# A change to a kernel

A Trainium2 kernel in raw Bass. Each change is traced through the code before it is run; then its result is given, and at the end why.

## The inputs

The reference program's inputs, by name, type and shape:

~~~text
L0_attn_x: float32 [4, 1024, 128]
L0_attn_Wq: float32 [2, 128, 128]
L0_attn_Wk: float32 [128, 128]
L0_attn_Wv: float32 [128, 128]
L0_attn_Wo: float32 [128, 256]
L0_ffn_wg1: float32 [128, 32]
L0_ffn_bg1: float32 [32]
L0_ffn_wg2: float32 [32, 40]
L0_ffn_bg2: float32 [40]
L0_ffn_We: float32 [20, 128, 128]
L0_ffn_be: float32 [20, 128]
L1_attn_W_in: float32 [384, 128]
L1_attn_W_out: float32 [128, 128]
L1_attn_ln_g: float32 [128]
L1_attn_ln_b: float32 [128]
L1_ffn_w1: float32 [4, 128, 512]
L1_ffn_b1: float32 [4, 512]
L1_ffn_w2: float32 [4, 512, 128]
L1_ffn_b2: float32 [4, 128]
L1_ffn_wr: float32 [128, 4]
L1_ffn_br: float32 [4]
L2_attn_q_w: float32 [128, 128]
L2_attn_q_b: float32 [128]
L2_attn_k_w: float32 [128, 128]
L2_attn_k_b: float32 [128]
L2_attn_v_w: float32 [128, 128]
L2_attn_v_b: float32 [128]
L2_attn_out_w: float32 [128, 128]
L2_attn_out_b: float32 [128]
L2_attn_rel_emb: float32 [32, 16]
L2_attn_grep_w: float32 [8, 8]
L2_attn_grep_b: float32 [8]
L2_attn_grep_a: float32 [16]
L2_ffn_w_q: float32 [2048, 128]
L2_ffn_keys: float32 [8, 32, 2, 128]
L2_ffn_expert_down: float32 [1024, 128]
L2_ffn_expert_up: float32 [1024, 128]
L2_ffn_norm_w: float32 [128]
L3_attn_A: float32 [64, 64]
L3_attn_Bm: float32 [128, 64]
L3_attn_W_imp: float32 [128, 64]
L3_attn_W_router: float32 [64, 128]
L3_attn_compress: float32 [64, 128, 128]
L3_attn_K: float32 [4096, 128]
L3_attn_V: float32 [4096, 128]
L3_ffn_gate_w: float32 [8, 128]
L3_ffn_expert_bias: float32 [8]
L3_ffn_w_up: float32 [8, 176, 128]
L3_ffn_w_down: float32 [8, 128, 176]
L3_ffn_shared_w_up: float32 [176, 128]
L3_ffn_shared_w_down: float32 [128, 176]
~~~

## The kernel

This version passes the check below. Parts that the changes do not touch are left out, as marked.

~~~python
from contextlib import ExitStack
import concourse.bass as bass
from concourse import mybir
import numpy as np
F32 = mybir.dt.float32
BF16 = mybir.dt.bfloat16
U32 = mybir.dt.uint32
ALU = mybir.AluOpType
ACT = mybir.ActivationFunctionType
AX = mybir.AxisListType
P = 128
B = 4
# ... lines 13 to 16 left out
PER_HALF = HALF // P
LN_EPS = 1e-5
class Event:
    def __init__(self, room, name, per, unit=1, ahead=False):
        self.sem, self.per, self.unit, self.ahead = room.sem(name), per, unit, int(ahead)
# ... lines 22 to 62 left out
class Steps:
    def __init__(self, eng, sem):
        self.eng, self.sem, self.n = eng, sem, 0
    def do(self, instruction):
        self.n += 1
        return instruction.then_inc(self.sem, 1)
# ... lines 69 to 71 left out
    def link(self, instruction):
        self.do(instruction)
        self.settle()
# ... lines 75 to 90 left out
    def sb(self, name, shape, dtype=F32):
        return self.ctx.enter_context(self.nc.sbuf_tensor(f"{self.stage}_{name}", shape, dtype))
    def psum(self, name, shape, dtype=F32):
        return self.ctx.enter_context(self.nc.psum_tensor(f"{self.stage}_{name}", shape, dtype))
    def sem(self, name):
        sem = self.nc.alloc_semaphore(f"{self.stage}_{name}")
        self.sems.append(sem)
        return sem
# ... lines 99 to 106 left out
        self.c, self.at = c, {n: room.sb(n, list(c[n].shape)) for n in c}
# ... lines 108 to 126 left out
def norm_stats(steps, dve, r, stats, moments):
    n = r.shape[1]
    for i in range(n):
        steps.do(dve.bn_stats(stats[:, i, :], r[:, i, :]))
    steps.settle()
    for i in range(n):
        last = dve.bn_aggr(moments[:, i, :], stats[:, i, :])
        if i + 1 < n:
            steps.do(last)
    return last
def norm_apply(dve, out, r, moments, rstd):
    for i in range(r.shape[1]):
        last = dve.tensor_scalar(out[:, i, :], r[:, i, :], moments[:, i, 0:1], rstd[:, i:i + 1],
                                 ALU.subtract, ALU.mult)
    return last
def rsqrt_on_pool(steps, pool, out, value, plus_eps, eps, power):
    steps.link(pool.tensor_tensor(plus_eps, value, eps, ALU.add))
    return pool.tensor_tensor(out, plus_eps, power, ALU.pow)
# ... lines 145 to 152 left out
def causal_attention_stage(nc, x_in, x_out, c, next_weights, next_x):
    HEADS = 2
    UNITS = TILES
    PAIRS = [(u + 2) // 2 for u in range(UNITS)]
    with ExitStack() as ctx:
# ... lines 158 to 164 left out
        power = m.sb("power", [P, 1]); eps = m.sb("eps", [P, 1])
# ... lines 166 to 177 left out
        stats = m.sb("stats", [P, 1, 6]); moments = m.sb("moments", [P, 2, 2])
        plus_eps = m.sb("plus_eps", [P, 2]); rstd = m.sb("rstd", [P, 2])
# ... lines 180 to 183 left out
        consts = m.event("consts", 0, 16); tables_in = m.event("tables_in", 0, 16); built = m.sem("built"); passed = m.sem("passed")
# ... lines 185 to 197 left out
        moments_ready = m.event("moments_ready", UNITS)
        rstd_ready = m.event("rstd_ready", UNITS)
        y_ready = m.event("y_ready", 1)
# ... lines 201 to 206 left out
        def _(sp):
# ... lines 208 to 213 left out
            def next_batch(b, following):
# ... lines 215 to 218 left out
                sp.wait_ge(y_ready.sem, y_ready.value(b, 1))
# ... lines 220 to 231 left out
        def _(pool):
            steps = Steps(pool, pool_steps)
            pool.memset(power[:], -0.5).then_inc(built, 1)
            pool.memset(eps[:], LN_EPS).then_inc(built, 1)
            pool.wait_ge(consts.sem, 16 * len(loads))
            pool.tensor_copy(ident_b[:], ident[:]).then_inc(built, 1)
            pool.tensor_copy(mask_b[:], mask_f[:]).then_inc(built, 1)
            pool.wait_ge(built, 4)
            with pool.Fori(0, B) as b:
# ... lines 241 to 247 left out
                for u in range(UNITS):
                    s = u % 2
                    pool.wait_ge(moments_ready.sem, moments_ready.value(b, u + 1))
                    rsqrt_on_pool(steps, pool, rstd[:, s:s + 1], moments[:, s, 1:2],
                                                plus_eps[:, s:s + 1], eps[:], power[:]).then_inc(rstd_ready.sem, rstd_ready.unit)
# ... lines 253 to 289 left out
        def _(dve):
            steps = Steps(dve, dve_steps)
            dve.wait_ge(tables_in.sem, 16 * len(tables))
            with dve.Fori(0, B) as b:
# ... lines 294 to 316 left out
                def residual(u):
# ... lines 318 to 328 left out
                    norm_stats(steps, dve, r[:, s:s + 1, :], stats[:, :, :], moments[:, s:s + 1, :]).then_inc(moments_ready.sem, moments_ready.unit)
                def normalise(u):
                    s = u % 2
                    dve.wait_ge(rstd_ready.sem, rstd_ready.value(b, u + 1))
                    return norm_apply(dve, y[:, u:u + 1, :], r[:, s:s + 1, :], moments[:, s:s + 1, :], rstd[:, s:s + 1])
                maxes(0)
                dve.wait_ge(x_res_in.sem, x_res_in.value(b, 1))
                for u in range(UNITS):
# ... lines 337 to 344 left out
                    if u >= 3:
                        steps.do(normalise(u - 3))
                keep_output(UNITS - 1)
                residual(UNITS - 2)
                steps.do(normalise(UNITS - 3))
                residual(UNITS - 1)
                steps.do(normalise(UNITS - 2))
                steps.settle()
                normalise(UNITS - 1).then_inc(y_ready.sem, y_ready.unit)
                steps.restart()
        @block.tensor
        def _(pe):
            pe.wait_ge(consts.sem, 16 * len(loads))
            pe.wait_ge(built, 4)
# ... lines 359 to 432 left out
def gated_experts_and_linear_attention_stage(nc, x_in, x_out, fetched, first_x, c, next_weights, next_x):
# ... lines 434 to 446 left out
    with ExitStack() as ctx:
        m = Room(ctx, nc, "ml")
        wg1, bg1, wg2, we, be, ident = (fetched.at[n] for n in ("wg1", "bg1", "wg2", "we", "be", "ident"))
        power = m.sb("power", [P, 2 * TILES]); eps = m.sb("eps", [P, PER_HALF]); eps_l2 = m.sb("eps_l2", [P, 2 * TILES])
# ... lines 451 to 458 left out
        moments = m.sb("moments", [P, 2, 2]); plus_eps = m.sb("plus_eps", [P, 2])
        rstd = m.sb("rstd", [P, 2])
# ... lines 461 to 466 left out
        minus_mean = m.sb("minus_mean", [P, 2]); mid_offset = m.sb("mid_offset", [P, 2, 2]); minus_one = m.sb("minus_one", [P, 2])
# ... lines 468 to 480 left out
        built = m.sem("built"); consts = m.sem("consts")
# ... lines 482 to 487 left out
        moments_ready, rstd_ready, mid_ready = (m.sem(n) for n in ("moments_ready", "rstd_ready", "mid_ready"))
        mid_moments_ready, mid_offset_ready, xn_ready, doubled, kv_ready, inv_ready = (
            m.sem(n) for n in ("mid_moments_ready", "mid_offset_ready", "xn_ready", "doubled", "kv_ready", "inv_ready"))
        w_sum_ready, r2_ready, moments2_ready, rstd2_ready, y_ready = (
            m.sem(n) for n in ("w_sum_ready", "r2_ready", "moments2_ready", "rstd2_ready", "y_ready"))
# ... lines 493 to 495 left out
        def after(eng, sem, count):
            if count > 0:
                eng.wait_ge(sem, count)
# ... lines 499 to 509 left out
        def fills_of_A():
            fills = [("xT", 0, g) for g in range(HALVES)] + [("hT", 0, g) for g in range(HALVES)]
            fills += [("gT", 0, g) for g in range(HALVES)]
            for w in range(SLOTS):
                b, k = divmod(w, PER_BATCH)
# ... lines 515 to 529 left out
        def outs_of(w):
            b, k = divmod(w, PER_BATCH)
# ... lines 532 to 536 left out
        def fills_of_V():
            fills = [("logits", 0)]
            for w in range(SLOTS):
                b, k = divmod(w, PER_BATCH)
# ... lines 541 to 554 left out
        def tiles_of(w):
            b, k = divmod(w, PER_BATCH)
# ... lines 557 to 559 left out
        def half_of(g):
            return slice(g * PER_HALF, (g + 1) * PER_HALF)
        EARLY_TILES, LATE_TILES = slice(0, TILES - 2), slice(TILES - 2, TILES)
        def rotate(eng, steps, w):
# ... lines 564 to 573 left out
            for i, t in enumerate(tiles):
                steps.do(eng.tensor_tensor(turned[:, i, 0, :].rearrange("p (a n) -> p a n", a=2), rotating[:, i],
                                           cos[:, t, :].rearrange("p (a n) -> p a n", a=2), ALU.mult))
            steps.link(eng.tensor_tensor(turned[:, :, 1, :], own[:, :, 2 * P:2 * P + 2 * ROT], sin[:, tiles[0]:tiles[1] + 1, :], ALU.mult))
            for i in range(2):
                steps.do(eng.tensor_tensor(rotating[:, i], first[:, i], second[:, i], ALU.add))
            steps.settle()
            eng.tensor_tensor(kv[:, b % 2, tiles[0]:tiles[1] + 1, :], own[:, :, 0:P], own[:, :, 3 * P:4 * P], ALU.mult).then_inc(kv_ready, 1)
        def wait_outs_free(eng, f):
            if f < 0:
                return
            w, rest = divmod(f, 2 * FILLS)
            n, i = divmod(rest, 2)
# ... lines 587 to 592 left out
        def _(sp):
# ... lines 594 to 597 left out
            def store(b, g):
                sp.wait_ge(y_ready, b * HALVES + g + 1)
                sp.dma_start(x_out[b][:, half_of(g), :], y[:, g]).then_inc(stored[g], 16)
# ... lines 601 to 613 left out
        def _(pool):
            steps = Steps(pool, pool_steps)
            pool.memset(power[:], -0.5).then_inc(built, 1)
            pool.memset(eps[:], LN_EPS).then_inc(built, 1)
            pool.memset(eps_l2[:], EPS_L2).then_inc(built, 1)
            pool.memset(minus_one[:], -1.0).then_inc(built, 1)
            pool.wait_ge(built, 5)
# ... lines 621 to 628 left out
            def root(w):
                pool.wait_ge(moments_ready, w + 1)
                rsqrt_on_pool(steps, pool, rstd[:], moments[:, :, 1], plus_eps[:], eps[:, 0:2], power[:, 0:2]).then_inc(rstd_ready, 1)
            def mid_root(w):
# ... lines 633 to 635 left out
                steps.do(pool.tensor_tensor(minus_mean[:], mid_moments[:, w % 2, :, 0], minus_one[:], ALU.mult))
                steps.link(rsqrt_on_pool(steps, pool, mid_rstd[:, w % 2], mid_moments[:, w % 2, :, 1], mid_plus_eps[:],
                                         eps[:, 0:2], power[:, 0:2]))
                pool.tensor_tensor(mid_offset[:, w % 2], minus_mean[:], mid_rstd[:, w % 2], ALU.mult).then_inc(mid_offset_ready, 1)
            def lengths(b, part):
# ... lines 641 to 645 left out
                rsqrt_on_pool(steps, pool, inv[:, b % 2, :, tiles], norms[:, b % 2, :, tiles], plus_eps_l2[:].rearrange(wide, a=2)[:, :, tiles],
                              eps_l2[:].rearrange(wide, a=2)[:, :, tiles], power[:].rearrange(wide, a=2)[:, :, tiles]).then_inc(inv_ready, 1)
            def root2(b, g):
                pool.wait_ge(moments2_ready, b * HALVES + g + 1)
                rsqrt_on_pool(steps, pool, rstd2[:, g], moments2[:, g, :, 1], plus_eps2[:, g], eps[:], power[:, 0:PER_HALF]).then_inc(rstd2_ready, 1)
            for w in range(SLOTS):
                b, k = divmod(w, PER_BATCH)
# ... lines 653 to 670 left out
        def _(act):
# ... lines 672 to 742 left out
            for w in range(SLOTS):
                b, k = divmod(w, PER_BATCH)
# ... lines 745 to 766 left out
        def _(dve):
            steps = Steps(dve, dve_steps)
            dve.memset(hT[H:H + 1, :, :], 1.0).then_inc(built, 1)
            def route(b):
# ... lines 771 to 774 left out
                for t in range(TILES):
                    steps.do(dve.max(best[:, t, :], logits[:, t, :]))
                steps.settle()
                dve.tensor_tensor(shifted[:], logits[:], spread(best[:, :, 0], 2, E), ALU.subtract).then_inc(shifted_ready, 1)
                steps.do(dve.tensor_tensor(chosen[:], logits[:], spread(best[:, :, 1], 2, E), ALU.is_ge))
            def gate(b):
                dve.wait_ge(exps_ready, b + 1)
                steps.link(dve.tensor_reduce(total[:], exps[:], AX.X, ALU.add))
                steps.do(dve.reciprocal(inv_total[:], total[:]))
# ... lines 784 to 814 left out
            def close(w):
                dve.wait_ge(pool_added, w + 1)
                dve.wait_ge(added, ADDED["close", w] - 1)
                after(dve, rstd_ready, w)
                dve.tensor_tensor(r[:, w % 2], r[:, w % 2], scaled[:, w % 2, :, 0, :], ALU.add).then_inc(added, 1)
                dve.wait_ge(added, ADDED["close", w])
                norm_stats(steps, dve, r[:, w % 2], stats[:], moments[:]).then_inc(moments_ready, 1)
            def normalise(w):
                b, tiles = tiles_of(w)
                dve.wait_ge(rstd_ready, w + 1)
                norm_apply(dve, mid[:, b % 2, pair_of(w), :], r[:, w % 2], moments[:], rstd[:]).then_inc(mid_ready, 1)
# ... lines 826 to 833 left out
            def close_out(b, g):
# ... lines 835 to 838 left out
                after(dve, y_ready, (b - 1) * HALVES + g + 1 if b else 0)
# ... lines 840 to 852 left out
            def normalise_out(b, g):
                dve.wait_ge(rstd2_ready, b * HALVES + g + 1)
                after(dve, stored[g], 16 * b)
                norm_apply(dve, y[:, g], r2[:, g], moments2[:, g], rstd2[:, g]).then_inc(y_ready, 1)
            route(0)
            gate(0)
            for w in range(SLOTS):
                b, k = divmod(w, PER_BATCH)
# ... lines 861 to 890 left out
        def _(pe):
# ... lines 892 to 910 left out
            def route(b):
                if b == 0:
                    pe.wait_ge(built, 5)
# ... lines 914 to 975 left out
            for w in range(SLOTS):
                b, k = divmod(w, PER_BATCH)
# ... lines 978 to 1002 left out
def experts_and_across_batches_stage(nc, x_in, x_out, fetched, first_x, c, next_weights, next_x, next_w_sim):
# ... lines 1004 to 1012 left out
    UNITS = TILES
    WORK = UNITS * CHUNKS
    with ExitStack() as ctx:
# ... lines 1016 to 1019 left out
        power = m.sb("power", [P, S]); eps = m.sb("eps", [P, S])
        gelu_b1 = m.sb("gelu_b1", [P, CHUNKS, E])
        idle = m.sb("idle", [E, P]); offset = m.sb("offset", [E, P]); idle_all = m.sb("idle_all", [P, P])
# ... lines 1023 to 1027 left out
        r = m.sb("r", [P, S, P]); stats = m.sb("stats", [P, S, 6]); moments = m.sb("moments", [P, S, 2])
        plus_eps = m.sb("plus_eps", [P, S]); rstd = m.sb("rstd", [P, S])
# ... lines 1030 to 1047 left out
        consts = m.sem("consts"); built = m.sem("built"); cleared = m.sem("cleared")
# ... lines 1049 to 1054 left out
        shifted_ready, exps_ready, gates_ready, began, moments_ready, rstd_ready, y1_ready = (
            m.sem(n) for n in ("shifted_ready", "exps_ready", "gates_ready", "began", "moments_ready", "rstd_ready", "y1_ready"))
        base_ready, gate_ready, biased_ready, exps2_ready, probs_ready, weighed, context_ready = (
            m.sem(n) for n in ("base_ready", "gate_ready", "biased_ready", "exps2_ready", "probs_ready", "weighed", "context_ready"))
        moments2_ready, rstd2_ready, y_ready, handed_on = (
            m.sem(n) for n in ("moments2_ready", "rstd2_ready", "y_ready", "handed_on"))
# ... lines 1061 to 1066 left out
        def after(eng, sem, count):
            if count > 0:
                eng.wait_ge(sem, count)
# ... lines 1070 to 1108 left out
        def _(sp):
# ... lines 1110 to 1114 left out
            def store(t):
                sp.wait_ge(y_ready, t + 1)
# ... lines 1117 to 1129 left out
        def _(pool):
            steps = Steps(pool, pool_steps)
            pool.memset(power[:], -0.5).then_inc(built, 1)
            pool.memset(eps[:], LN_EPS).then_inc(built, 1)
            pool.wait_ge(built, 2)
            pool.wait_ge(consts, 16 * len(loads))
            def root1(t):
                pool.wait_ge(moments_ready, t + 1)
                rsqrt_on_pool(steps, pool, rstd[:], moments[:, :, 1], plus_eps[:], eps[:], power[:]).then_inc(rstd_ready, 1)
# ... lines 1139 to 1143 left out
            def root2(t):
                pool.wait_ge(moments2_ready, t + 1)
                rsqrt_on_pool(steps, pool, rstd2[:], moments2[:, :, 1], plus_eps2[:], eps[:], power[:]).then_inc(rstd2_ready, 1)
# ... lines 1147 to 1154 left out
            def hand_on(t):
                pool.wait_ge(y_ready, t + 1)
# ... lines 1157 to 1228 left out
        def _(dve):
            steps = Steps(dve, dve_steps)
            def route(t):
# ... lines 1232 to 1236 left out
                for s in range(S):
                    steps.do(dve.max(best[:, s, :], logits[:, s, :]))
                steps.settle()
                dve.tensor_tensor(shifted[:], logits[:, :, 0:E], spread(best[:, :, 0], 2, E), ALU.subtract).then_inc(shifted_ready, 1)
                steps.do(dve.tensor_tensor(chosen[:], logits[:, :, 0:E], spread(best[:, :, 1], 2, E), ALU.is_ge))
# ... lines 1242 to 1271 left out
            def close1(t):
                dve.wait_ge(O.free.sem, taken_from_O(t, E - 1))
                norm_stats(steps, dve, r[:], stats[:], moments[:]).then_inc(moments_ready, 1)
            def normalise1(t):
                dve.wait_ge(rstd_ready, t + 1)
                after(dve, base_ready, t)
                norm_apply(dve, y1[:], r[:], moments[:], rstd[:]).then_inc(y1_ready, 1)
# ... lines 1279 to 1285 left out
            def score(t):
                dve.wait_ge(V.free.sem, taken_from_V("qkv", t, S - 1))
                after(dve, context_ready, t)
                for i in range(S):
                    steps.do(dve.tensor_tensor(product[:, i, :].rearrange("p (j n) -> p j n", j=S),
# ... lines 1291 to 1294 left out
            def bias_scores(t):
                dve.wait_ge(gate_ready, t + 1)
                steps.link(dve.tensor_scalar(gate[:], gate[:], 1.0, None, ALU.add))
                steps.do(dve.reciprocal(ga[:], gate[:, :, :, 0]))
# ... lines 1299 to 1321 left out
            def close2(t):
# ... lines 1323 to 1325 left out
                after(dve, y_ready, t)
# ... lines 1327 to 1329 left out
            def normalise2(t):
# ... lines 1331 to 1333 left out
                norm_apply(dve, y[:, t % 2], r2[:], moments2[:], rstd2[:]).then_inc(y_ready, 1)
            def add_idle():
# ... lines 1336 to 1339 left out
                dve.tensor_tensor(offset[:], b2[:], idle[:], ALU.subtract).then_inc(idle_ready, 1)
# ... lines 1341 to 1345 left out
            def prepare_blocks():
# ... lines 1347 to 1349 left out
                steps.do(dve.tensor_scalar(w[:, 0:P], w[:, 0:P], SCALE, None, ALU.mult))
                steps.do(dve.tensor_scalar(bias[:, 0:P], bias[:, 0:P], SCALE, None, ALU.mult))
                steps.do(dve.tensor_reduce(grep_b2[:], grep_b[:].rearrange("p (a e) -> p a e", a=2), AX.X, ALU.add))
# ... lines 1353 to 1363 left out
            steps.do(dve.memset(ones[:], 1.0))
            steps.do(dve.memset(logits[:], -3e38))
            steps.do(dve.memset(gelu_b1[:], 0.0))
# ... lines 1367 to 1412 left out
        def _(pe):
# ... lines 1414 to 1435 left out
            def output(t, n):
                e, k = divmod(n, PER_EXPERT)
# ... lines 1438 to 1454 left out
            def offsets(t):
# ... lines 1456 to 1458 left out
                for s in range(S):
                    ins = pe.matmul(bank[:, s * P:(s + 1) * P], gT[:, t % 2, s * P:(s + 1) * P], offset[:], start=True, stop=True)
# ... lines 1461 to 1495 left out
            def similarities():
# ... lines 1497 to 1500 left out
                for n in range(2 * KEY_HEADS):
                    for upper in range(2):
                        first = place_of_keys(*divmod(n, 2), upper)
# ... lines 1504 to 1508 left out
            for t in range(UNITS + 2):
                for n in range(CHUNKS):
# ... lines 1511 to 1540 left out
                    if LAG <= done < WORK + LAG:
                        output(*divmod(done - LAG, CHUNKS))
def product_keys_stage(nc, x_in, x_out, fetched, first_x, w_sim, next_weights, next_x):
# ... lines 1544 to 1555 left out
    GROUPS = B * HALVES
# ... lines 1557 to 1562 left out
    with ExitStack() as ctx:
        m = Room(ctx, nc, "pk")
        down, up, gain, ident, corners = (fetched.at[n] for n in ("down", "up", "gain", "ident", "corners"))
        power = m.sb("power", [P, TILES]); eps = m.sb("eps", [P, TILES])
# ... lines 1567 to 1571 left out
        plus_eps = m.sb("plus_eps", [P, PER_HALF]); plus_eps_rms = m.sb("plus_eps_rms", [P, TILES])
# ... lines 1573 to 1582 left out
        moments = m.sb("moments", [P, PER_HALF, 2]); rstd = m.sb("rstd", [P, PER_HALF])
# ... lines 1584 to 1588 left out
        built = m.sem("built"); laid = m.sem("laid")
# ... lines 1590 to 1596 left out
        moments_ready, rstd_ready, y_ready = (m.sem(n) for n in ("moments_ready", "rstd_ready", "y_ready"))
        dve_steps, pool_steps = m.sem("dve_steps"), m.sem("pool_steps")
        def after(eng, sem, count):
            if count > 0:
                eng.wait_ge(sem, count)
        def gelus_beside(t):
            if t == 0:
                return []
            g, k = divmod(t + PER_HALF - 1, PER_HALF)
            return [(g, k * PER_TILE + i) for i in range(PER_TILE)] if g < GROUPS else []
# ... lines 1607 to 1629 left out
        def half_of(g):
            return slice(g % HALVES * PER_HALF, (g % HALVES + 1) * PER_HALF)
# ... lines 1632 to 1636 left out
        def _(sp):
# ... lines 1638 to 1640 left out
            def store(g):
                sp.wait_ge(y_ready, g + 1)
                sp.dma_start(x_out[g // HALVES][:, half_of(g), :], y[:, g % 2]).then_inc(stored[g % 2], 16)
            load(1)
            next_weights.load(sp)
            for g in range(GROUPS):
                if g % HALVES == 1 and g // HALVES + 2 < B:
                    load(g // HALVES + 2)
                if g == GROUPS - 1:
# ... lines 1650 to 1653 left out
            for g in range(2):
                sp.wait_ge(stored[g], 16 * GROUPS // 2)
        @block.gpsimd
        def _(pool):
            steps = Steps(pool, pool_steps)
            pool.memset(power[:], -0.5).then_inc(built, 1)
            pool.memset(eps[:], LN_EPS).then_inc(built, 1)
            pool.memset(eps_rms[:], EPS).then_inc(built, 1)
            pool.wait_ge(built, 3)
            def norm(b):
                pool.wait_ge(squared, b + 1)
                rsqrt_on_pool(steps, pool, inv[:], mean_sq[:], plus_eps_rms[:], eps_rms[:], power[:]).then_inc(inv_ready, 1)
            def rsqrt(g):
                pool.wait_ge(moments_ready, g + 1)
                rsqrt_on_pool(steps, pool, rstd[:], moments[:, :, 1], plus_eps[:], eps[:, 0:PER_HALF],
                              power[:, 0:PER_HALF]).then_inc(rstd_ready, 1)
# ... lines 1670 to 1676 left out
            rsqrt(GROUPS - 1)
        @block.scalar
        def _(act):
# ... lines 1680 to 1740 left out
            for t in range(ALL):
                b, at = divmod(t, TILES)
# ... lines 1743 to 1762 left out
        def _(dve):
# ... lines 1764 to 1770 left out
            def tops_of(t, heads):
                dve.wait_ge(A.free.sem, taken_from_A("sims", t, 0))
                for h in heads:
                    for s in range(2):
                        steps.do(dve.max(tops[:, h, s, :], keys_of(sims[:, t % KEPT], h, s)))
# ... lines 1776 to 1783 left out
            def pairs_of(t):
                steps.settle()
                steps.do(dve.tensor_reduce(largest[:], tops[:].rearrange("p h s k -> p h (s k)"), AX.X, ALU.max,
                                           apply_absolute_value=True))
                steps.do(dve.tensor_tensor(pairs[:], spread(tops[:, :, 0, :], 3, TOP),
                                           spread(tops[:, :, 1, :], 2, TOP), ALU.add))
            def best_of(t):
                steps.settle()
                for h in range(HEADS):
                    steps.do(dve.max(best[:, h, :], pairs[:, h].rearrange("p a b -> p (a b)")))
# ... lines 1794 to 1805 left out
            def weigh(t):
                g, at = divmod(t, PER_HALF)
# ... lines 1808 to 1811 left out
            def finish(g):
                dve.wait_ge(up_full, g + 1)
                after(dve, rstd_ready, g)
                dve.tensor_tensor(r[:], to_dve[:].rearrange("p (t d) -> p t d", d=P),
                                  x[g // HALVES % 2][:, half_of(g), :], ALU.add).then_inc(up_free, 1)
                dve.wait_ge(up_free, g + 1)
                norm_stats(steps, dve, r[:], stats[:], moments[:]).then_inc(moments_ready, 1)
            def normalise(g):
                dve.wait_ge(rstd_ready, g + 1)
                after(dve, stored[g % 2], 16 * (g // 2))
                norm_apply(dve, y[:, g % 2], r[:], moments[:], rstd[:]).then_inc(y_ready, 1)
# ... lines 1823 to 1830 left out
            for t in range(ALL):
                b, at = divmod(t, TILES)
# ... lines 1833 to 1863 left out
            finish(GROUPS - 1)
            normalise(GROUPS - 1)
            steps.restart()
        @block.tensor
        def _(pe):
# ... lines 1869 to 1877 left out
            def score(t):
                b, at = divmod(t, TILES)
# ... lines 1880 to 1882 left out
            def transpose_parts(t, s):
                pe.wait_ge(low_ready, t + 1)
                bank = claim_A()
                for n in range(PER_FILL):
                    h, c = divmod(s * PER_FILL + n, FILLS)
# ... lines 1888 to 1892 left out
            def project_down(numbers):
                for g, ch in numbers:
                    b, half = divmod(g, HALVES)
# ... lines 1896 to 1922 left out
            def project_up(t):
                g, i = divmod(t, PER_HALF)
# ... lines 1925 to 1942 left out
            for t in range(ALL):
                b, at = divmod(t, TILES)
# ... lines 1945 to 1960 left out
                        project_down(beside[1:2])
                    add_level(t, h)
                    if h == 0 and t > 0:
                        project_up(t - 1)
            pe.wait_ge(weighed_ready, ALL)
            project_up(ALL - 1)
def top_keys_stage(nc, x_in, x_out, fetched, first_x, c, next_weights, next_x):
    STATE, NEURONS, KEYS, TOP = 64, 64, 4096, 8
    WIDE = 2 * HALF
    CHUNKS = KEYS // WIDE
    HALF_RANK = P // 2
    FIRST, LATER = 16, 8
    RADIX = (FIRST, LATER, LATER)
    CHUNKS_OF = T // FIRST
    SQUEEZES = KEYS // HALF * 2
    ALL = B * TILES
    GROUPS = B * HALVES
    KEPT = 4
    SLOTS = 8
    MIX_LAG = 6
    CLOSE_LAG = 5
    NORM_LAG = 3 * PER_HALF + 2
    KEPT_R = 2 * PER_HALF
    SQRT_WIDTH = float(P) ** 0.5
    with ExitStack() as ctx:
        m = Room(ctx, nc, "tk")
        bmT, a_first, aT_first, w_imp, router, ident = (fetched.at[n] for n in ("bmT", "a", "aT", "w_imp", "router", "ident"))
        powers = [m.sb(f"powers{i}", [STATE, n, STATE]) for i, n in enumerate(RADIX)]; power_T = m.sb("power_T", [STATE, STATE])
        inputs = m.sb("inputs", [P, FIRST, STATE])
# ... lines 1990 to 1997 stand in the diff
        state = m.sb("state", [STATE, B]); state_wide = m.sb("state_wide", [STATE, HALVES, P])
        importance = m.sb("importance", [P, B, TILES]); imp = m.sb("imp", [P, B, TILES])
        pref_max = m.sb("pref_max", [P, B, TILES]); pref_sum = m.sb("pref_sum", [P, B, TILES])
        imp_max = m.sb("imp_max", [P, B]); imp_wide = m.sb("imp_wide", [P, B, P]); imp_sum = m.sb("imp_sum", [P, B])
        share = m.sb("share", [P, B, TILES]); neuron_pair = m.sb("neuron_pair", [P, 2 * B]); neuron = m.sb("neuron", [NEURONS, B])
        neuron_two = m.sb("neuron_two", [P, B]); neuron_sum = m.sb("neuron_sum", [P, B]); both = m.sb("both", [NEURONS, 2, NEURONS])
        squeeze = m.sb("squeeze", [P, B, P])
        scores = m.sb("scores", [P, KEPT, KEYS])
        compress = scores[:, 0:2, :].rearrange("n s (c d) -> n (s c) d", d=P)
        x_all = scores[:, 2, :].rearrange("p (b t d) -> p b t d", b=B, d=P)
        pref = scores[:, 3, 0:B * TILES * NEURONS].rearrange("p (b t n) -> p b t n", b=B, t=TILES)
        squeeze_rows = scores[0:2 * B, 2:4, :].rearrange("n s (c d) -> n (s c) d", d=P)
        best = m.sb("best", [P, SLOTS, TOP]); index = [m.sb(f"index{i}", [P, TOP], U32) for i in range(SLOTS)]
        minus = m.sb("minus", [P, SLOTS, 1]); weight = m.sb("weight", [P, SLOTS, TOP])
        total = m.sb("total", [P, 2 * TILES]); inv = m.sb("inv", [P, KEPT_R])
        r = m.sb("r", [P, KEPT_R, P]); stats = m.sb("stats", [P, KEPT_R, 6])
        moments = m.sb("moments", [P, KEPT_R, 2]); rstd = m.sb("rstd", [P, KEPT_R]); offset = m.sb("offset", [P, KEPT_R])
        y = m.sb("y", [P, TILES, P])
        score_banks = [m.psum(f"to_act{i}", [P, WIDE]) for i in range(2)]
        to_act = [bank[:, i * HALF:(i + 1) * HALF] for bank in score_banks for i in range(2)]
        to_dve = [m.psum(f"to_dve{i}", [P, HALF]) for i in range(4)]
        mix_banks = to_dve
        big = m.event("big", 0, 16); built = m.sem("built")
        x_loaded = [m.event(f"x_loaded{b}", 1, 16) for b in range(B)]; x_again = [m.sem(f"x_again{g}") for g in range(HALVES)]; stored = [m.sem(f"stored{i}") for i in range(2)]
        X = m.ring("X", to_act[0:2], B * HALVES)
        L = m.ring("L", to_act[2:4], B * HALVES)
        CA = m.ring("CA", to_act[0:2], SQUEEZES // 2)
        CD = m.ring("CD", to_dve[0:2], SQUEEZES // 2)
        importance_bank = to_act[2]
        inputs_full, inputs_ready = m.sem("inputs_full"), m.sem("inputs_ready")
        power_full, power_ready = m.sem("power_full"), m.sem("power_ready")
        fold_full, fold_ready = m.sem("fold_full"), m.sem("fold_ready")
        router_ready, importance_full = m.sem("router_ready"), m.sem("importance_full")
        chain_full, chain_ready, exp_ready = m.sem("chain_full"), m.sem("chain_ready"), m.sem("exp_ready")
        squeeze_full, squeeze_ready = m.sem("squeeze_full"), m.sem("squeeze_ready")
        S = m.ring("S", score_banks, 0)
# ... lines 2034 to 2040 stand in the diff
        def made_by(step):
            l, m = STEPS[step]
            new = [(l, i) for i in range(m + 1, 2 * m + 1)]
            if 2 * m < RADIX[l]:
                return new, [], True
            return new[:-1], ([(l + 1, 1)] if l + 1 < len(RADIX) else []), l + 1 < len(RADIX)
        def copies_by(step):
            rows, base, turned = made_by(step)
            return 1 + len(base) + turned
        POWERS_AFTER = [sum(copies_by(s) for s in range(n)) for n in range(len(STEPS) + 1)]
        def after(eng, sem, count):
            if count > 0:
                eng.wait_ge(sem, count)
        def scores_kept(t):
            queries = 1 + min(max(t - 1, 0), B - 1)
            return S.free.value(0, (t + 1) * CHUNKS + queries)
        def query_kept(b):
            return S.free.value(0, b + 1 + (CHUNKS * (b + 1) if b else 0))
        def half_of(g):
            return slice(g % HALVES * PER_HALF, (g % HALVES + 1) * PER_HALF)
        block = m.begin()
        @block.sync
        def _(sp):
            for b in range(1, B):
                sp.dma_start(x_all[:, b], x_in[b]).then_inc(x_loaded[b].sem, x_loaded[b].unit)
            for dst, src in big_loads:
                sp.dma_start(dst, src).then_inc(big.sem, 16)
            next_weights.load(sp)
            def load(g):
                sp.wait_ge(r_ready, (g + 1 - HALVES) * PER_HALF)
                sp.dma_start(x[:, half_of(g)], x_in[g // HALVES][:, half_of(g), :]).then_inc(x_again[g % HALVES], 16)
            def store(g):
                sp.wait_ge(y_ready, (g + 1) * PER_HALF)
                sp.dma_start(x_out[g // HALVES][:, half_of(g), :], y[:, half_of(g), :]).then_inc(stored[g % HALVES], 16)
            for g in range(HALVES, GROUPS + HALVES):
                if g < GROUPS:
                    load(g)
                if g == GROUPS + 1:
                    for i in range(HALVES):
                        sp.wait_ge(stored[i], 16 * (B - 1))
                    sp.dma_start(next_x.x[:], x_out[0]).then_inc(next_x.arrived, 16)
                store(g - HALVES)
            for i in range(HALVES):
                sp.wait_ge(stored[i], 16 * B)
        @block.gpsimd
        def _(pool):
            steps = Steps(pool, pool_steps)
# ... lines 2088 to 2102 stand in the diff
                after(pool, mixed, t + 1 - SLOTS)
                for k in range(TOP):
                    pool.indirect_dma_start(
                        out=values[:, slot, k, :], out_offset=None, in_=c["values"],
                        in_offset=bass.IndirectOffsetOnAxis(ap=index[slot][:, k:k + 1], axis=0)).then_inc(gathered[slot], 16)
            for t in range(ALL + CLOSE_LAG):
                if t < ALL:
                    gather(t)
                g, at = divmod(t - CLOSE_LAG, PER_HALF)
                if g >= 0 and at == PER_HALF - 1:
                    root(g)
        @block.scalar
        def _(act):
            def take_x(b):
                for g in range(HALVES):
                    act.wait_ge(X.full.sem, X.to_take(0))
                    bank = X.take()
                    act.activation(xT[:, b, g * HALF:(g + 1) * HALF], bank[:], ACT.Copy).then_inc(X.free.sem, 1)
            def exponents(b):
                act.wait_ge(L.free.sem, L.free.value(0, (b + 1) * HALVES))
                act.activation(pref[:, b], pref[:, b], ACT.Exp).then_inc(exp_ready, 1)
            take_x(0)
            take_x(1)
            act.wait_ge(inputs_full, 1)
            act.activation(inputs[:, 0:FIRST // 2, :].rearrange("p n s -> p (n s)"), to_dve[2][:], ACT.Copy).then_inc(inputs_ready, 1)
            take_x(2)
            take_x(3)
            for b in range(B):
                exponents(b)
            act.wait_ge(chain_ready, 2)
# ... lines 2133 to 2158 left out
            def normalise(t):
                g, at = divmod(t, PER_HALF)
                own = t % KEPT_R
                if at == 0:
                    act.wait_ge(offset_ready, g + 1)
                    after(act, stored[g % HALVES], 16 * (g // HALVES))
                act.activation(y[:, t % TILES, :], r[:, own, :], ACT.Identity, bias=offset[:, own:own + 1],
                               scale=rstd[:, own:own + 1]).then_inc(y_ready, 1)
# ... lines 2167 to 2187 left out
        def _(dve):
            steps = Steps(dve, dve_steps)
            steps.do(dve.memset(neuron_pair[:], 0.0))
            for l in range(len(RADIX)):
                steps.do(dve.tensor_copy(powers[l][:, 0, :], ident[0:STATE, 0:STATE]))
            for h in range(2):
                steps.do(dve.tensor_copy(both[:, h, :], ident[0:NEURONS, 0:NEURONS]))
# ... lines 2195 to 2214 left out
            def keep_chunks(group):
                dve.wait_ge(fold_full, group + 1)
                dve.tensor_copy(chunk[:, 2 * group:2 * group + 2, :],
                                to_dve[2 + group][0:STATE, 0:2 * CHUNKS_OF].rearrange("s (b c) -> s b c", b=2)).then_inc(fold_ready, 1)
# ... lines 2219 to 2266 left out
            steps.do(dve.reciprocal(imp_sum[:], to_dve[1][:, 0:B]))
# ... lines 2268 to 2271 left out
            steps.do(dve.tensor_tensor(neuron_two[:], to_dve[3][:, 0:B], imp_sum[:], ALU.mult))
# ... lines 2273 to 2277 left out
                dve.tensor_tensor(neuron_pair[own, h * B:(h + 1) * B], neuron_two[own, :], neuron_sum[own, :], ALU.mult).then_inc(chain_ready, 1)
            for n in range(1, SQUEEZES, 2):
                dve.wait_ge(CD.full.sem, CD.to_take(0))
                bank = CD.take()
                dve.tensor_copy(squeeze_rows[:, n * PER_HALF:(n + 1) * PER_HALF, :],
                                bank[0:2 * B, :].rearrange("p (r d) -> p r d", d=P)).then_inc(CD.free.sem, 1)
            dve.wait_ge(squeeze_full, 1)
            for h in range(2):
                dve.tensor_copy(squeeze[:, :, h * NEURONS:(h + 1) * NEURONS],
                                to_act[0][:].rearrange("p (r h b) -> p h b r", h=2, b=B)[:, h]).then_inc(squeeze_ready, 1)
            dve.wait_ge(squeeze_ready, 2)
            steps.restart()
            def select(t):
                slot = t % SLOTS
                dve.wait_ge(S.free.sem, scores_kept(t))
                after(dve, mixed, t + 1 - SLOTS)
                dve.max(best[:, slot, :], scores[:, t % KEPT, :]).then_inc(best_ready, 1)
                dve.wait_ge(best_ready, t + 1)
                dve.max_index(index[slot][:], best[:, slot, :], scores[:, t % KEPT, :]).then_inc(index_ready, 1)
            def close(t):
                g, at = divmod(t, PER_HALF)
                own = t % KEPT_R
                if at == 0:
                    after(dve, x_again[g % HALVES], 16 * (g // HALVES))
                dve.wait_ge(mixed, t + 1)
                dve.wait_ge(weight_ready, t + 1)
                after(dve, y_ready, t + 1 - KEPT_R)
                steps.link(dve.reciprocal(inv[:, own:own + 1], total[:, t % (2 * TILES):t % (2 * TILES) + 1]))
                dve.scalar_tensor_tensor(r[:, own, :], mix_banks[t % len(mix_banks)][:, 0:P], inv[:, own:own + 1],
                                         x[:, t % TILES, :], ALU.mult, ALU.add).then_inc(r_ready, 1)
# ... lines 2308 to 2320 stand in the diff
            pe.wait_ge(fetched.arrived.sem, fetched.all_in)
            def turn(b):
                if b == 0:
                    pe.wait_ge(first_x.arrived, 16)
                else:
                    pe.wait_ge(x_loaded[b].sem, x_loaded[b].value(0, 1))
                source_of = x_all[:, b] if b else x[:]
                for g in range(HALVES):
                    transpose_tiles(pe, X, 0, [source_of[:, g * PER_HALF + i, :] for i in range(PER_HALF)], ident[:])
            def multiply(step):
                l, m = STEPS[step]
                rows, base, turned = made_by(step)
                pe.wait_ge(power_ready, 1 + POWERS_AFTER[step])
                before = aT_first if step == 0 else power_T
                if turned:
                    pe.matmul(to_dve[0][0:STATE, 0:STATE], powers[l][:, m, :], before[:], start=True, stop=True)
                n = len(rows) + len(base)
                pe.matmul(to_dve[1][0:STATE, 0:n * STATE], before[:], powers[l][:, 1:n + 1, :].rearrange("s n e -> s (n e)"),
                          start=True, stop=True).then_inc(power_full, 1)
            def prefer(b, g):
                if L.must_wait(0):
                    pe.wait_ge(L.free.sem, L.to_claim(0))
                bank = L.claim()
                pe.wait_ge(X.free.sem, X.free.value(0, b * HALVES + g + 1))
                for i in range(PER_HALF):
                    t = g * PER_HALF + i
                    ins = pe.matmul(bank[:, i * NEURONS:(i + 1) * NEURONS], xT[:, b, t * P:(t + 1) * P], router[:],
                                    start=True, stop=True)
                ins.then_inc(L.full.sem, 1)
            def input_weights():
# ... lines 2351 to 2354 left out
            def sum_chunks(group):
                pe.wait_ge(inputs_ready, 2)
                pe.wait_ge(X.free.sem, X.free.value(0, (group + 1) * 2 * HALVES))
                moving = xT[:, 2 * group:2 * group + 2, :].rearrange("p b (c j) -> p b c j", j=FIRST)
                out = to_dve[2 + group][0:STATE, 0:2 * CHUNKS_OF].rearrange("s (b c) -> s b c", b=2)
# ... lines 2360 to 2386 left out
            turn(2)
            prefer(1, 1)
            multiply(4)
            sum_chunks(0)
            turn(3)
            prefer(2, 0)
            multiply(5)
            prefer(2, 1)
            multiply(6)
            sum_chunks(1)
            multiply(7)
            prefer(3, 0)
            sum_blocks()
            multiply(8)
            prefer(3, 1)
            multiply(9)
            sum_states()
            pe.wait_ge(fold_ready, 5)
            pe.matmul(to_dve[2][:, 0:B], w_imp[:], state[:], start=True, stop=True).then_inc(fold_full, 1)
            for i in range(HALVES):
                pe.matmul(to_dve[i][:, 0:P], state_wide[:, i, :], w_imp[:], start=True, stop=True).then_inc(fold_full, 1)
            pe.wait_ge(L.free.sem, L.free.value(1, 0))
            pe.wait_ge(router_ready, 1)
            for b in range(2):
                for t in range(TILES):
                    ins = pe.matmul(importance_bank[:, b * TILES + t:b * TILES + t + 1], xT[:, b, t * P:(t + 1) * P], h_proj[:, b:b + 1],
                                    start=True, stop=True)
            ins.then_inc(importance_full, 1)
            pe.wait_ge(chain_ready, 1)
# ... lines 2416 to 2422 stand in the diff
                for t in range(TILES):
                    ins = pe.matmul(to_dve[2][0:NEURONS, b:b + 1], pref[:, b, t, :], share[:, b, t:t + 1], start=t == 0, stop=t == TILES - 1)
            ins.then_inc(chain_full, 1)
            pe.wait_ge(chain_ready, 5)
            pe.matmul(to_dve[3][:, 0:B], both[:].rearrange("n h k -> n (h k)"), neuron[:], start=True, stop=True)
            pe.matmul(to_dve[3][:, B:2 * B], ones[0:NEURONS, :], neuron[:], start=True, stop=True).then_inc(chain_full, 1)
            pe.wait_ge(big.sem, 16 * len(big_loads))
            pe.wait_ge(chain_ready, 7)
            for n in range(SQUEEZES):
                ring = CD if n % 2 else CA
                if ring.must_wait(0):
                    pe.wait_ge(ring.free.sem, ring.to_claim(0))
                bank = ring.claim()
                pe.matmul(bank[0:2 * B, :], neuron_pair[:],
                          compress[:, n * PER_HALF:(n + 1) * PER_HALF, :].rearrange("p r d -> p (r d)"),
                          start=True, stop=True).then_inc(ring.full.sem, 1)
            pe.wait_ge(CA.free.sem, CA.free.value(1, 0))
            pe.wait_ge(CD.free.sem, CD.free.value(1, 0))
            for n in range(HALF_RANK):
                ins = pe.transpose(to_act[0][:, n * 2 * B:(n + 1) * 2 * B], squeeze_rows[:, n, :], ident[0:2 * B, 0:2 * B])
            ins.then_inc(squeeze_full, 1)
            pe.wait_ge(squeeze_ready, 2)
            def project_q(n):
                if S.must_wait(0):
                    pe.wait_ge(S.free.sem, S.to_claim(0))
                bank = S.claim()
                for g in range(HALVES):
                    half = slice(g * HALF, (g + 1) * HALF)
                    ins = pe.matmul(bank[:, half], squeeze[:, n, :], xT[:, n, half], start=True, stop=True)
                ins.then_inc(S.full.sem, 1)
            project_q(0)
            def mix(t):
                slot = t % SLOTS
                pe.wait_ge(scaled, t + 1)
                after(pe, r_ready, t + 1 - len(mix_banks))
# ... lines 2458 to 2461 left out
            for t in range(ALL):
                b, at = divmod(t, TILES)
# ... lines 2464 to 2481 left out
def routed_experts_stage(nc, x_in, x_out, fetched, first_x):
# ... lines 2483 to 2486 left out
    UNITS = HALVES * PAIRS
# ... lines 2488 to 2492 left out
    with ExitStack() as ctx:
# ... lines 2494 to 2500 left out
        power = m.sb("power", [P, PER_HALF]); eps = m.sb("eps", [P, PER_HALF]); plus_eps = m.sb("plus_eps", [P, PER_HALF])
# ... lines 2502 to 2510 left out
        moments = m.sb("moments", [P, PER_HALF, 2]); rstd = m.sb("rstd", [P, PER_HALF])
# ... lines 2512 to 2518 left out
        built, cast = m.sem("built"), m.sem("cast")
# ... lines 2520 to 2526 left out
        moments_ready, rstd_ready, y_ready = (m.sem(n) for n in ("moments_ready", "rstd_ready", "y_ready"))
# ... lines 2528 to 2530 left out
        def after(eng, sem, count):
            if count > 0:
                eng.wait_ge(sem, count)
        def fills_of_A():
            fills = [("xT", 0, g) for g in range(HALVES)] + [("shared", 0, n) for n in range(SHARED)]
            for unit in range(ALL):
                b, u = divmod(unit, UNITS)
# ... lines 2538 to 2548 left out
        def half_of(g):
            return slice(g * PER_HALF, (g + 1) * PER_HALF)
# ... lines 2551 to 2554 left out
        def _(sp):
# ... lines 2556 to 2558 left out
            def store(b, g):
                sp.wait_ge(y_ready, b * HALVES + g + 1)
                sp.dma_start(x_out[b][:, half_of(g), :], y[:, g]).then_inc(stored[g], 16)
# ... lines 2562 to 2571 left out
        def _(pool):
            steps = Steps(pool, pool_steps)
            pool.memset(power[:], -0.5).then_inc(built, 1)
            pool.memset(eps[:], LN_EPS).then_inc(built, 1)
            pool.wait_ge(built, 2)
# ... lines 2577 to 2580 left out
            def root(b, g):
                pool.wait_ge(moments_ready, b * HALVES + g + 1)
                rsqrt_on_pool(steps, pool, rstd[:], moments[:, :, 1], plus_eps[:], eps[:], power[:]).then_inc(rstd_ready, 1)
# ... lines 2584 to 2594 left out
        def _(act):
# ... lines 2596 to 2633 left out
            for unit in range(ALL):
                b, u = divmod(unit, UNITS)
# ... lines 2636 to 2653 left out
        def _(dve):
# ... lines 2655 to 2658 left out
            def score_of(b):
# ... lines 2660 to 2663 left out
                for t in range(TILES):
                    steps.do(dve.max(best[:, t, :], biased[:, t, :]))
# ... lines 2666 to 2671 left out
            def scale(unit):
                b, u = divmod(unit, UNITS)
# ... lines 2674 to 2688 left out
            def finish(b, g):
                half = b * HALVES + g
                dve.wait_ge(turned_full, half + 1)
                after(dve, y_ready, half)
                dve.tensor_tensor(r[:], turned[:].rearrange("p (t d) -> p t d", d=P), x[b % 3][:, half_of(g), :],
                                  ALU.add).then_inc(turned_free, 1)
                dve.wait_ge(turned_free, half + 1)
                norm_stats(steps, dve, r[:], stats[:], moments[:]).then_inc(moments_ready, 1)
            def normalise(b, g):
                dve.wait_ge(rstd_ready, b * HALVES + g + 1)
                after(dve, stored[g], 16 * b)
                norm_apply(dve, y[:, g], r[:], moments[:], rstd[:]).then_inc(y_ready, 1)
# ... lines 2701 to 2703 left out
            for unit in range(ALL):
                b, u = divmod(unit, UNITS)
# ... lines 2706 to 2726 left out
        def _(pe):
# ... lines 2728 to 2744 left out
            def shared_hidden(b, n):
                g, tail = divmod(n, 2)
# ... lines 2747 to 2761 left out
            def widen(unit):
                b, u = divmod(unit, UNITS)
                g, pair = divmod(u, PAIRS)
# ... lines 2765 to 2784 left out
            def project_down(unit):
                g, pair = divmod(unit % UNITS, PAIRS)
# ... lines 2787 to 2810 left out
            for unit in range(ALL):
                b, u = divmod(unit, UNITS)
# ... lines 2813 to 3003 left out
~~~

## The check

Each version is built for the chip and then run in the instruction-level simulator with its race detector on. The run must end, and the outputs must be finite and agree with the reference within bounds. A version can fail by a data race, a semaphore race, a deadlock, NaN or inf, wrong values, a read of memory that it has not written, or a refusal by the build. The simulator fills memory that was never written with NaN and refuses most reads of bytes that still belong to an earlier tile.

## Change 1, to the kernel above

~~~diff
--- before.py
+++ after.py
@@ -1990,8 +1990,7 @@
         h_proj = m.sb("h_proj", [P, B])
         keys = m.sb("keys", [P, KEYS])
         ones = m.sb("ones", [P, P])
-        power = m.sb("power", [P, PER_HALF]); eps = m.sb("eps", [P, PER_HALF]); plus_eps = m.sb("plus_eps", [P, PER_HALF])
-        minus_one = m.sb("minus_one", [P, PER_HALF]); minus_mean = m.sb("minus_mean", [P, PER_HALF])
+        power = m.sb("power", [P, PER_HALF]); eps = m.sb("eps", [P, 1]); plus_eps = m.sb("plus_eps", [P, KEPT_R])
         x = first_x.x; xT = m.sb("xT", [P, B, T])
         values = m.sb("values", [P, SLOTS, TOP, P])
         chunk = m.sb("chunk", [STATE, B, CHUNKS_OF]); block_sum = m.sb("block_sum", [STATE, B, LATER])
@@ -2034,7 +2033,8 @@
         best_ready, minus_ready, index_ready, weight_ready, scaled, mixed = (
             m.sem(n) for n in ("best_ready", "minus_ready", "index_ready", "weight_ready", "scaled", "mixed"))
         gathered = [m.sem(f"gathered{i}") for i in range(SLOTS)]
-        r_ready, moments_ready, offset_ready, y_ready = (m.sem(n) for n in ("r_ready", "moments_ready", "offset_ready", "y_ready"))
+        r_ready, moments_ready, plus_eps_ready, rstd_ready, offset_ready, y_ready = (
+            m.sem(n) for n in ("r_ready", "moments_ready", "plus_eps_ready", "rstd_ready", "offset_ready", "y_ready"))
         dve_steps, pool_steps = m.sem("dve_steps"), m.sem("pool_steps")
         big_loads = [(compress, c["compress"]), (keys[:], c["keys"])]
         STEPS = [(l, m) for l, radix in enumerate(RADIX) for m in (1, 2, 4, 8) if m < radix]
@@ -2088,15 +2088,11 @@
             pool.memset(ones[:], 1.0).then_inc(built, 1)
             pool.memset(power[:], -0.5).then_inc(built, 1)
             pool.memset(eps[:], LN_EPS).then_inc(built, 1)
-            pool.memset(minus_one[:], -1.0).then_inc(built, 1)
-            pool.wait_ge(built, 4)
+            pool.wait_ge(built, 3)
             def root(g):
                 group = half_of(g)
-                pool.wait_ge(moments_ready, (g + 1) * PER_HALF)
-                after(pool, offset_ready, g)
-                steps.do(pool.tensor_tensor(minus_mean[:], moments[:, group, 0], minus_one[:], ALU.mult))
-                steps.link(rsqrt_on_pool(steps, pool, rstd[:, group], moments[:, group, 1], plus_eps[:], eps[:], power[:]))
-                pool.tensor_tensor(offset[:, group], minus_mean[:], rstd[:, group], ALU.mult).then_inc(offset_ready, 1)
+                pool.wait_ge(plus_eps_ready, g + 1)
+                pool.tensor_tensor(rstd[:, group], plus_eps[:, group], power[:], ALU.pow).then_inc(rstd_ready, 1)
             def gather(t):
                 slot = t % SLOTS
                 pool.wait_ge(index_ready, t + 1)
@@ -2308,13 +2304,29 @@
                 dve.wait_ge(r_ready, t + 1)
                 steps.link(dve.bn_stats(stats[:, own, :], r[:, own, :]))
                 dve.bn_aggr(moments[:, own, :], stats[:, own, :]).then_inc(moments_ready, 1)
+            def add_eps(g):
+                group = half_of(g)
+                dve.wait_ge(moments_ready, (g + 1) * PER_HALF)
+                after(dve, rstd_ready, g - 1)
+                dve.tensor_scalar(plus_eps[:, group], moments[:, group, 1], LN_EPS, None, ALU.add).then_inc(plus_eps_ready, 1)
+            def offset_of(g):
+                group = half_of(g)
+                dve.wait_ge(rstd_ready, g + 1)
+                dve.scalar_tensor_tensor(offset[:, group], moments[:, group, 0], -1.0, rstd[:, group],
+                                         ALU.mult, ALU.mult).then_inc(offset_ready, 1)
             for t in range(ALL + CLOSE_LAG):
                 if t < ALL:
                     select(t)
                 if t >= CLOSE_LAG:
                     close(t - CLOSE_LAG)
+                    g, at = divmod(t - CLOSE_LAG, PER_HALF)
+                    if at == PER_HALF - 1:
+                        add_eps(g)
+                    if at == 1 and g >= 1:
+                        offset_of(g - 1)
                 if t % TILES == TILES - 1:
                     steps.restart()
+            offset_of(GROUPS - 1)
             steps.restart()
         @block.tensor
         def _(pe):
@@ -2416,7 +2428,7 @@
             for b in range(B):
                 ins = pe.transpose(to_dve[0][:, b * P:(b + 1) * P], imp_wide[:, b, :], ident[:])
             ins.then_inc(chain_full, 1)
-            pe.wait_ge(built, 4)
+            pe.wait_ge(built, 3)
             pe.wait_ge(chain_ready, 4)
             pe.matmul(to_dve[1][:, 0:B], ones[:], imp_sum[:], start=True, stop=True).then_inc(chain_full, 1)
             for b in range(B):
~~~

### Trace

1. The hunks in order.
 - Buffers: `eps` shrinks to `[P, 1]`, `plus_eps` grows to `[P, KEPT_R]`, and `minus_one` and `minus_mean` go.
 - Semaphores: `plus_eps_ready` and `rstd_ready` are added.
 - Pool: the `minus_one` memset goes and the `built` wait falls from 4 to 3. `root(g)` becomes one `pow` from `plus_eps[:, group]` to `rstd[:, group]`.
 - DVE: `add_eps(g)` and `offset_of(g)` are new, called after `close`, with one `offset_of(GROUPS - 1)` after the loop.
 - PE: its `built` wait falls from 4 to 3.

2. Sizes. `KEPT_R = 2 * PER_HALF`, and `half_of(g)` alternates between two halves. `r[:, own, :]` computed with `x[:, t % TILES, :]`, and two halves per batch, fit PER_HALF = 4, TILES = 8, KEPT_R = 8, ALL = 32, GROUPS = 8. Per partition, `eps` goes from 16 to 4 bytes, `plus_eps` from 16 to 32, and 32 bytes are removed. Space shrinks.

3. Does `built` still reach its waits? The increments are `ones`, `power` and `eps`: three. Pool and PE both wait for 3. PE reads `ones` and Pool reads `power`, both covered by the full count. The printed `root` no longer reads `eps` or the removed names, and no printed line of this stage uses the removed names elsewhere. The DVE and Activation lines left out cannot be checked for such a use.

4. Operands. `dve.tensor_scalar(plus_eps[:, group], moments[:, group, 1], LN_EPS, None, ALU.add)` has the same form as the existing `gate` line with `1.0, None, ALU.add`. Output and input are both `[P, 4]`, fp32, in SBUF. `scalar_tensor_tensor` with -1.0 and two mults gives (mean * -1) * rstd, the old offset. The `pow` takes `[P, 4]` on all sides, with SBUF operands, so Pool's lack of PSUM access does not matter. All DVE inputs start at partition 0, so the quadrant hazard in the Trainium skill's VectorE page does not arise.

5. Read-after-write along the chain. `bn_aggr(...).then_inc(moments_ready, 1)` is followed in `add_eps` by `dve.wait_ge(moments_ready, (g + 1) * PER_HALF)`. For g = 0 that is 4, reached after close(3); for g = 7 it is 32, after close(31). The VectorE page warns that same-engine order alone does not make such a read safe; this wait does. Pool waits `plus_eps_ready` g+1, incremented by `add_eps(g)`. `offset_of` waits `rstd_ready` g+1. Activation waits `offset_ready` g+1 and reads both `offset` and `rstd`; the DVE increment followed its own wait on `rstd_ready`, so `rstd` is ordered through it. The old direct Pool-to-Activation ordering is replaced, not lost.

6. Can `add_eps(g)` overwrite `plus_eps` still read by `root(g-2)`? `after(dve, rstd_ready, g - 1)`: for g = 2 it waits for 1, which is root(0) complete. For g = 0 and 1 nothing is waited for, and the halves are fresh and distinct. For g = 7 it waits for 6, root(5). Exact.

7. Can `root(g)` overwrite `rstd` while group g-2 is still being used? The removed `after(pool, offset_ready, g)` must be accounted for. Take g = 2, tiles 8 to 11. close(11) does `after(dve, y_ready, t + 1 - KEPT_R)`, which is 4, so normalise(0..3) are complete. Each of them came after `offset_ready` 1, hence offset_of(0) is complete as well. Then come `moments_ready` 12, add_eps(2), `plus_eps_ready` 3 and root(2). Both readers of the first half, Activation and DVE, lie before the write. The same chain protects the write of `offset` in offset_of(2).

8. Does `bn_aggr` for a new tile overwrite `moments` read by an older `offset_of`? close(8) waits `y_ready` 1. normalise(0) needed `offset_ready` 1, so offset_of(0), which reads all of half 0, has ended, and add_eps(0) ended before it. The `bn_stats` and `bn_aggr` of tile 8 sit after that wait. For tile 28, `y_ready` 21 means tile 20 of group 5 is normalised, so offset_of(5) is complete. No overlap.

9. Does the later offset deadlock DVE against Pool? DVE meets offset_of(g-1) after close(4g+1), at loop t = 4g+6. Pool meets root(g-1) at t = 4g+4, after gather(4g+4), which wants `index_ready` 4g+5 and `mixed` 4g-3. DVE has already run select(4g+6), so the index count is at least 4g+7. It has also closed tile 4g+1, which required `mixed` 4g+2. For g = 1, DVE is at t = 10 and Pool needs index 9 and mixed 1. Pool gets through.

10. Does it deadlock against Activation? With NORM_LAG = 14, Activation presumably reaches normalise(4g) around its t = 4g+14; its loop is left out. offset_of(g) comes at DVE t = 4g+10, after close(4g+5). That close wants `y_ready` 4g-2, `mixed` 4g+6 and `weight_ready` 4g+6. The y count concerns tiles up to 4g-3, all of group g-1, whose offset is made after close(4g+1), earlier on DVE. select(4g+10) wants scores four tiles older than Activation's position. With MIX_LAG 6, mix(4g+5) belongs to step 4g+11, also before 4g+14. The old offset needed close(4g+3) and the new one needs close(4g+5), so the move uses two tiles of the slack.

11. Last trips. At t = 34, close(29) has at = 1 and runs offset_of(6). At t = 36, close(31) runs add_eps(7), and Pool's t = 36 runs root(7). The call `offset_of(GROUPS - 1)` then makes `offset_ready` 8, so each group gets exactly one offset: 0 to 6 in the loop and 7 after it. close(31) wants `y_ready` 24, tiles of groups 0 to 5, with offsets already made. No circle.

12. Semaphore hygiene. `plus_eps_ready` and `offset_ready` rise only on DVE, `rstd_ready` only on Pool, by one each and in chain order. The new instructions use no `steps` count, so `steps.restart()` is unaffected, and Pool's `steps` is now merely unused in the printed lines. Both new semaphores come from `m.sem`, which lists them with the stage's others. The stage names roughly 55, against the 256 on the core, of which some are reserved.

13. Weighing. No fault is found. The riskiest new access is root(g) rewriting `rstd` after its own offset wait was removed; `after(dve, y_ready, t + 1 - KEPT_R)` in `close` closes it. What risk remains lies in the Activation loop that is left out and in unseen uses of the removed buffers. The forecast is that the version passes.

Verdict before the run: it passes the check (chance of passing: 91 in 100).

### Result

The version passed the check. It also gave the right result on a Trainium2 chip.

## Why change 1 passed

A near version deadlocked:

~~~text
DeadlockException: Deadlock detected!
simulate(): machine quiescent with 19 timeline(s) still parked — deadlock:
  core 0 I-18697: parked on SemWait { wait: SyncWait { sync_type: semaphore, id: 151, ant_name: Some("tk_r_ready"), wait_mode: sem_ge_imm, wait_value: Some(4), wait_reg: None }, receive_overhead_ns: 0 }
  core 0 I-18737: parked on SemWait { wait: SyncWait { sync_type: semaphore, id: 139, ant_name: Some("tk_index_ready"), wait_mode: sem_ge_imm, wait_value: Some(1), wait_reg: None }, receive_overhead_ns: 8 }
[cut]
~~~

From that version to this one:

~~~diff
--- before.py
+++ after.py
@@ -2429,5 +2429,5 @@
                 ins = pe.transpose(to_dve[0][:, b * P:(b + 1) * P], imp_wide[:, b, :], ident[:])
             ins.then_inc(chain_full, 1)
-            pe.wait_ge(built, 4)
+            pe.wait_ge(built, 3)
             pe.wait_ge(chain_ready, 4)
             pe.matmul(to_dve[1][:, 0:B], ones[:], imp_sum[:], start=True, stop=True).then_inc(chain_full, 1)
~~~

The easiest break was the count on `built`. Removing `pool.memset(minus_one[:], -1.0).then_inc(built, 1)` leaves three printed increments: `ones`, `power` and `eps`. Two engines wait on that semaphore, so both counts had to fall. In this version Pool waits `pool.wait_ge(built, 3)`, and PE waits the same before the matmul that reads `ones`.

The near version differs in one line: PE still had `pe.wait_ge(built, 4)`. From the code, four can never come, so PE never issues the `ones` matmul or anything after it.

The message fits. `tk_index_ready` at 1 is Pool's `gather(0)`, so Pool had passed its own wait and nothing had been selected. `tk_r_ready` at 4 is the sync engine's `load(2)`, (2 + 1 - 2) * 4, waiting for tiles that were never closed. PE's own wait is not among the printed entries; the single differing line pins it as the root.

Two waits, the first of them already in `close` before the change, guard the buffer reuse. `after(dve, y_ready, t + 1 - KEPT_R)` keeps `root(g)` off an `rstd` half still in use, and `after(dve, rstd_ready, g - 1)` guards `plus_eps`. Dropping either was not run.

The deciding rule comes from the code: a wait must not exceed the increments its semaphore can receive.

The trace in hindsight. Step 3 decided it: three increments, with Pool and PE both waiting for 3. Step 7 closed the riskiest buffer reuse.

One detail is false. Step 10 says the y count covers "tiles up to 4g-3, all of group g-1". The count 4g-2 covers tiles 0 to 4g-3, which takes only 4g-4 and 4g-3 from group g-1. The step's conclusion stands.

Step 10 also guessed at the left-out Activation loop, and step 3 left unseen uses of the removed names open. The build and the simulator pass settle both for this version; the separate chip run gave the right result.

To carry over. When a change removes an instruction that increments a shared setup semaphore, recount the increments left and check the wait value on every engine that waits on it, not just the engine that was edited.
